# A change to a kernel

A Trainium2 kernel in raw Bass. Each change is traced through the code before it is run; then its result is given, and at the end why.

## The inputs

From the reference program:

~~~python
kernel_name = 'mk_conv_seq_d2_conv_nhwc128_r4_410a8e'
~~~

The reference program's inputs, by name, type and shape:

~~~text
x: float32 [1, 128, 128, 32]
L0_conv_ln1_w: float32 [32]
L0_conv_ln1_b: float32 [32]
L0_conv_left1: float32 [32, 32]
L0_conv_left2: float32 [32, 32]
L0_conv_right1: float32 [32, 32]
L0_conv_right2: float32 [32, 32]
L0_conv_ln2_w: float32 [32]
L0_conv_ln2_b: float32 [32]
L0_conv_out_w: float32 [32, 32]
L0_conv_gate: float32 [32, 32]
L1_conv_W_left: float32 [32, 32]
L1_conv_b_left: float32 [32]
L1_conv_W_right: float32 [32, 32]
L1_conv_b_right: float32 [32]
L1_conv_W_gate: float32 [32, 32]
L1_conv_b_gate: float32 [32]
L1_conv_W_eq: float32 [32, 32]
L1_conv_b_eq: float32 [32]
L1_conv_W_out: float32 [32, 32]
L1_conv_b_out: float32 [32]
L1_conv_ln_scale: float32 [32]
L1_conv_ln_bias: float32 [32]
~~~

## The kernel

This version passes the check below.

~~~python
import concourse.bass as bass
from concourse import mybir
from contextlib import ExitStack
P = 128
CH = 32
GRP = P // CH
CHUNKS = 8
SPC = P // CHUNKS
COLS = SPC * CH
BLK = COLS // P
EPS = 1e-5
MATS = ["left1", "right1", "left2", "right2", "gate0", "out0", "wleft", "weq", "wgate", "wright", "wout"]
VECS = ["ln1_w", "ln1_b", "ln2_w", "ln2_b", "b_left", "b_eq", "b_right", "b_gate"]
ROWS = ["ln_scale", "ln_bias", "b_out"]
SUMS1 = [(0, 1), (1, 2), (2, 3), (3, 4), (4, 6), (6, 8)]
ROOTS1 = [(0, 1), (1, 2), (2, 3), (3, 4), (4, 8)]
OWN_CENTRE = 1
ROOTS3 = [(0, 4), (4, 6), (6, 7), (7, 8)]
FINAL_AT = {8: [0, 1], 9: [2, 3]}
POOL_SQ = 5
def pair_layers(nc, x, weights, rows, out):
    fp32, bf16 = mybir.dt.float32, mybir.dt.bfloat16
    ALU, ACT, AX = mybir.AluOpType, mybir.ActivationFunctionType, mybir.AxisListType
    x_tok_dram = x[0].rearrange("s r c -> r s c")
    out_tok_dram = out[0].rearrange("s r c -> r s c")
    n_w = weights.shape[1]
    with ExitStack() as ctx:
        def sb(name, shape, dt=fp32):
            return ctx.enter_context(nc.sbuf_tensor(name, shape, dt))
        def sem(name):
            return ctx.enter_context(nc.semaphore(name))
        w_rep = sb("w_rep", [P, n_w])
        row_rep = sb("row_rep", [P, len(ROWS), CH])
        mask = sb("mask", [P, GRP, CH])
        ident = sb("ident", [P, P])
        center_blk = sb("center_blk", [P, P])
        lr_blk = sb("lr_blk", [P, GRP, 4, CH])
        gate0_blk = sb("gate0_blk", [P, P])
        out0_raw_blk = sb("out0_raw_blk", [P, P])
        out0_scaled = sb("out0_scaled", [P, CH])
        out0_blk = sb("out0_blk", [P, P])
        q_bias = sb("q_bias", [P, 1])
        leq = sb("leq", [P, CH])
        leq_blk = sb("leq_blk", [P, P])
        leq_bias = sb("leq_bias", [P, 1])
        gate1_blk = sb("gate1_blk", [P, P])
        right_blk = sb("right_blk", [P, P])
        right_bias = sb("right_bias", [P, 1])
        wout_mean = sb("wout_mean", [P, 1])
        wout_c = sb("wout_c", [P, CH])
        wout_blk = sb("wout_blk", [P, P])
        bo_mean = sb("bo_mean", [P, 1])
        bo_c = sb("bo_c", [P, 3, CH])
        bo_part = sb("bo_part", [P, 3, CH], bf16)
        bo_rows = sb("bo_rows", [P, SPC, CH], bf16)
        ones_rows = sb("ones_rows", [P, P], bf16)
        x_tok = sb("x_tok", [P, P, CH])
        xc = sb("xc", [P, P, CH])
        sq = sb("sq", [P, P, CH])
        xnT = sb("xnT", [P, CHUNKS, COLS])
        sig_lr = sb("sig_lr", [P, 3, 2 * COLS // 2])
        lr = sb("lr", [P, 2 * CH, P])
        p_sb = sb("p_sb", [P, CH, P])
        p_sq = sb("p_sq", [P, CH, P])
        acc_p = sb("acc_p", [P, 4, P])
        acc_q = sb("acc_q", [P, 2, 4, P])
        gT = sb("gT", [P, CHUNKS, COLS])
        st = sb("st", [P, 3, P])
        mean = sb("mean", [P, 2, P])
        std = sb("std", [P, 3, P])
        rstd = sb("rstd", [P, 3, P])
        eps = sb("eps", [P, 1])
        t_tok = sb("t_tok", [P, 2, SPC, CH])
        tT = sb("tT", [P, 2, COLS])
        u = sb("u", [P, 2, COLS])
        x1T = sb("x1T", [P, 3, COLS])
        x1_sum = sb("x1_sum", [P, CHUNKS, BLK])
        rsum = sb("rsum", [P, CHUNKS, BLK])
        sig1 = sb("sig1", [P, 2, COLS])
        o_a = sb("o_a", [P, 2, COLS])
        oT = sb("oT", [P, 2, COLS])
        y = lr[:, 0:CH, :].rearrange("p f s -> p (f s)").rearrange("p (s c) -> p s c", c=CH)
        yn = lr[:, CH:2 * CH, :].rearrange("p f s -> p (f s)").rearrange("p (s c) -> p s c", c=CH)
        bank = ctx.enter_context(nc.psum_tensor("bank", [P, 8, COLS], fp32))
        def vec(name):
            i = len(MATS) * CH + VECS.index(name)
            return w_rep[:, i:i + 1]
        def mat(name):
            i = MATS.index(name) * CH
            return w_rep[:, i:i + CH]
        x_in = [sem(f"x_in{c}") for c in range(CHUNKS)]
        w_in, r_in, x_out = sem("w_in"), sem("r_in"), sem("x_out")
        zeroed, consts, blks, dvw, wstep = sem("zeroed"), sem("consts"), sem("blks"), sem("dvw"), sem("wstep")
        ctr_ready, oscaled, wprod, out0_ready = sem("ctr_ready"), sem("oscaled"), sem("wprod"), sem("out0_ready")
        mean1, centred1_pool, centred1, squared1 = sem("mean1"), sem("centred1_pool"), sem("centred1"), sem("squared1")
        var1, root1, rstd1, xn_ready, xn_pool = sem("var1"), sem("root1"), sem("rstd1"), sem("xn_ready"), sem("xn_pool")
        lr_blk_ready = sem("lr_blk_ready")
        step, eps_set, warm = sem("step"), sem("eps_set"), sem("warm")
        xnT_ps, xnT_ready = sem("xnT_ps"), sem("xnT_ready")
        lr_ps, lr_sig, lr_ready = sem("lr_ps"), sem("lr_sig"), sem("lr_ready")
        tri_ps, p_ready, psq_ready = sem("tri_ps"), sem("p_ready"), sem("psq_ready")
        accq_pool, var2, root2, rstd2 = sem("accq_pool"), sem("var2"), sem("root2"), sem("rstd2")
        pool_step = sem("pool_step")
        g_ps, g_ready = sem("g_ps"), sem("g_ready")
        t0_ready, t_ready, tT_ps, tT_ready = sem("t0_ready"), sem("t_ready"), sem("tT_ps"), sem("tT_ready")
        q_ps, xT_ps, u_ready, x1_ready = sem("q_ps"), sem("xT_ps"), sem("u_ready"), sem("x1_ready")
        rs_ps, rs_ready, l_ps, g1_ps, sig1_ready = (
            sem("rs_ps"), sem("rs_ready"), sem("l_ps"), sem("g1_ps"), sem("sig1_ready"))
        oa_ready, oT_ready = sem("oa_ready"), sem("oT_ready")
        y_ps, y_ready, ysq_ready, yn_ready = sem("y_ps"), sem("y_ready"), sem("ysq_ready"), sem("yn_ready")
        var3, root3, rstd3 = sem("var3"), sem("root3"), sem("rstd3")
        scaled, final = sem("scaled"), sem("final")
        TT, Q, XT, L, G, RS, Y = 0, 1, 2, 3, 4, 5, 6
        block = ctx.enter_context(nc.Block())
        @block.sync
        def _(sp):
            for c in range(CHUNKS):
                sp.dma_start(x_tok[:, c * SPC:(c + 1) * SPC, :],
                             x_tok_dram[:, c * SPC:(c + 1) * SPC, :]).then_inc(x_in[c], 16)
            for c in range(CHUNKS):
                sp.wait_ge(final, c + 1)
                sp.dma_start(out_tok_dram[:, c * SPC:(c + 1) * SPC, :],
                             sq[:, c * SPC:(c + 1) * SPC, :]).then_inc(x_out, 16)
            sp.wait_ge(x_out, 16 * CHUNKS)
        @block.gpsimd
        def _(pool):
            nc.gpsimd.memset(mask[:], 0.0).then_inc(zeroed, 1)
            nc.gpsimd.memset(ident[:], 0.0).then_inc(zeroed, 1)
            nc.gpsimd.memset(ones_rows[:], 0.0).then_inc(zeroed, 1)
            pool.wait_ge(zeroed, 3)
            nc.gpsimd.affine_select(out=ident[:], in_=ident[:], compare_op=ALU.not_equal, fill=1.0,
                                    base=0, pattern=[[-1, P]], channel_multiplier=1).then_inc(consts, 1)
            for g in range(GRP):
                pool.wait_ge(consts, 1 + g)
                nc.gpsimd.memset(mask[g * CH:(g + 1) * CH, g, :], 1.0).then_inc(consts, 1)
            for i in range(3):
                pool.wait_ge(consts, 5 + i)
                nc.gpsimd.memset(ones_rows[i * CH:i * CH + 1, :], 1.0).then_inc(consts, 1)
            pool.wait_ge(consts, 8)
            nc.gpsimd.memset(bo_rows[3 * CH:P], 0.0).then_inc(consts, 1)
            def center(b):
                lo, hi = SUMS1[b][0] * SPC, SUMS1[b][1] * SPC
                pool.wait_ge(mean1, b + 1 - OWN_CENTRE)
                nc.gpsimd.tensor_tensor(xc[:, lo:hi, :], x_tok[:, lo:hi, :],
                                        mean[:, 0:1, lo:hi].rearrange("p a s -> p s a").to_broadcast([P, hi - lo, CH]),
                                        ALU.subtract).then_inc(centred1_pool, 1)
            def normalise1(c):
                s = slice(c * SPC, (c + 1) * SPC)
                pool.wait_ge(rstd1, next(n for n, (lo, hi) in enumerate(ROOTS1) if lo <= c < hi) + 1)
                nc.gpsimd.tensor_tensor(xc[:, s, :], xc[:, s, :],
                                        rstd[:, 0:1, s].rearrange("p a s -> p s a").to_broadcast([P, SPC, CH]),
                                        ALU.mult).then_inc(xn_pool, 1)
            def block_diagonal(dst, src):
                nc.gpsimd.tensor_tensor(dst.rearrange("p (g c) -> p g c", g=GRP),
                                        src.rearrange("p (a c) -> p a c", a=1).to_broadcast([P, GRP, CH]),
                                        mask[:], ALU.mult).then_inc(blks, 1)
            pool.wait_ge(consts, 9)
            pool.wait_ge(w_in, 16)
            nc.gpsimd.tensor_scalar(out0_scaled[:], mat("out0"), vec("ln2_w"), None, ALU.mult).then_inc(oscaled, 1)
            block_diagonal(out0_raw_blk[:], mat("out0"))
            nc.gpsimd.tensor_tensor(lr_blk[:],
                                    w_rep[:, 0:4 * CH].rearrange("p (a m c) -> p a m c", a=1, m=4)
                                    .to_broadcast([P, GRP, 4, CH]),
                                    mask[:].rearrange("p g (a c) -> p g a c", a=1).to_broadcast([P, GRP, 4, CH]),
                                    ALU.mult).then_inc(lr_blk_ready, 1)
            center(1)
            center(2)
            normalise1(1)
            center(3)
            normalise1(2)
            center(4)
            normalise1(3)
            center(5)
            block_diagonal(gate0_blk[:], mat("gate0"))
            nc.gpsimd.tensor_tensor(leq[:], mat("wleft"), mat("weq"), ALU.add).then_inc(pool_step, 1)
            nc.gpsimd.tensor_tensor(leq_bias[:], vec("b_left"), vec("b_eq"), ALU.add).then_inc(pool_step, 1)
            nc.gpsimd.tensor_scalar(right_bias[:], vec("b_right"), float(P), None, ALU.mult).then_inc(pool_step, 1)
            for c in range(4, CHUNKS):
                normalise1(c)
            pool.wait_ge(pool_step, 3)
            block_diagonal(leq_blk[:], leq[:])
            block_diagonal(gate1_blk[:], mat("wgate"))
            block_diagonal(right_blk[:], mat("wright"))
            pool.wait_ge(dvw, 1)
            block_diagonal(wout_blk[:], wout_c[:])
            for b in range(1, POOL_SQ):
                pool.wait_ge(psq_ready, b + 1)
                if b > 1:
                    pool.wait_ge(pool_step, 3 + b - 1)
                prev = p_sq[:, 0:4, :] if b == 1 else acc_q[:, 0]
                nc.gpsimd.tensor_tensor(acc_q[:, 0], prev, p_sq[:, 4 * b:4 * b + 4, :],
                                        ALU.add).then_inc(pool_step if b < POOL_SQ - 1 else accq_pool, 1)
            def normalise2(c):
                s = slice(c * SPC, (c + 1) * SPC)
                pool.wait_ge(rstd2, 1 if c < 2 else 2)
                if c >= 2:
                    pool.wait_ge(tT_ps, c - 1)
                nc.gpsimd.tensor_tensor(t_tok[:, c % 2], p_sb[:, :, s].rearrange("p e s -> p s e"),
                                        rstd[:, 1:2, s].rearrange("p a s -> p s a").to_broadcast([P, SPC, CH]),
                                        ALU.mult).then_inc(t_ready, 1)
            def times_right(c):
                pool.wait_ge(oa_ready, c + 1)
                pool.wait_ge(rs_ready, c + 1)
                if c >= 2:
                    pool.wait_ge(y_ps, c - 1)
                nc.gpsimd.tensor_tensor(oT[:, c % 2].rearrange("p (b k) -> p b k", b=BLK),
                                        o_a[:, c % 2].rearrange("p (b k) -> p b k", b=BLK),
                                        rsum[:, c:c + 1, :].rearrange("p a b -> p b a").to_broadcast([P, BLK, P]),
                                        ALU.mult).then_inc(oT_ready, 1)
            def bias3(c):
                s = slice(c * SPC, (c + 1) * SPC)
                pool.wait_ge(scaled, c + 1)
                nc.gpsimd.tensor_tensor(sq[:, s, :], yn[:, s, :], row_rep[:, 1:2, :].to_broadcast([P, SPC, CH]),
                                        ALU.add).then_inc(final, 1)
            pool.wait_ge(r_in, 16)
            normalise2(1)
            for i in range(CHUNKS + 2):
                if i >= 2:
                    times_right(i - 2)
                if i + 2 < CHUNKS:
                    normalise2(i + 2)
                for c in FINAL_AT.get(i, []):
                    bias3(c)
            for c in range(4, CHUNKS):
                bias3(c)
        @block.scalar
        def _(act):
            act.dma_start(w_rep[:], weights.rearrange("(a p) n -> a p n", a=1).to_broadcast([GRP, CH, n_w])
                          ).then_inc(w_in, 16)
            act.dma_start(row_rep[:], rows.rearrange("(a v) c -> a v c", a=1).to_broadcast([P, len(ROWS), CH])
                          ).then_inc(r_in, 16)
            def square1(b):
                lo, hi = SUMS1[b][0] * SPC, SUMS1[b][1] * SPC
                if b < OWN_CENTRE:
                    act.wait_ge(centred1, b + 1)
                else:
                    act.wait_ge(centred1_pool, b + 1 - OWN_CENTRE)
                nc.scalar.activation(sq[:, lo:hi, :], xc[:, lo:hi, :], ACT.Square).then_inc(squared1, 1)
            def root(layer, chunks, done):
                lo, hi = chunks[0] * SPC, chunks[1] * SPC
                nc.scalar.activation(std[:, layer, lo:hi], st[:, layer, lo:hi], ACT.Sqrt, scale=1.0 / CH,
                                     bias=eps[:]).then_inc(done, 1)
            def root1_of(b):
                act.wait_ge(var1, 6 if b == len(ROOTS1) - 1 else b + 1)
                root(0, ROOTS1[b], root1)
            def affine1(c):
                act.wait_ge(xnT_ps, c + 1)
                nc.scalar.activation(xnT[:, c], bank[:, c % 2], ACT.Identity, bias=vec("ln1_b"),
                                     scale=vec("ln1_w")).then_inc(xnT_ready, 1)
            def sigmoid_lr(c, h):
                j = 2 * c + h
                act.wait_ge(lr_ps, j + 1)
                if j >= 3:
                    act.wait_ge(lr_ready, j - 2)
                lo = 2 + 2 * (j % 3)
                src = bank[:, lo:lo + 2].rearrange("p b (s f) -> p (b s) f", f=4 * CH)
                nc.scalar.activation(sig_lr[:, j % 3].rearrange("p (s f) -> p s f", f=2 * CH),
                                     src[:, :, 0:2 * CH], ACT.Sigmoid).then_inc(lr_sig, 1)
            act.wait_ge(eps_set, 1)
            nc.scalar.activation(std[:, 0, 0:1], eps[:], ACT.Sqrt).then_inc(warm, 1)
            act.wait_ge(warm, 1)
            square1(0)
            root1_of(0)
            act.wait_ge(w_in, 16)
            affine1(0)
            square1(1)
            root1_of(1)
            square1(2)
            affine1(1)
            root1_of(2)
            square1(3)
            root1_of(3)
            square1(4)
            for c in range(CHUNKS):
                for h in range(2):
                    sigmoid_lr(c, h)
                if c + 2 < CHUNKS:
                    affine1(c + 2)
                if c == 0:
                    square1(5)
                if c == 1:
                    root1_of(4)
            for b in range(8):
                act.wait_ge(tri_ps, b + 1)
                src = bank[:, b].rearrange("p (e s) -> p e s", e=4)
                nc.scalar.activation(p_sb[:, 4 * b:4 * b + 4, :], src, ACT.Copy).then_inc(p_ready, 1)
                nc.scalar.activation(p_sq[:, 4 * b:4 * b + 4, :], src, ACT.Square).then_inc(psq_ready, 1)
            for c in range(CHUNKS):
                if c == 4:
                    act.wait_ge(var2, 1)
                    root(1, (0, CHUNKS), root2)
                act.wait_ge(g_ps, c + 1)
                nc.scalar.activation(gT[:, c], bank[:, c], ACT.Sigmoid).then_inc(g_ready, 1)
            def evacuate_tT(c):
                act.wait_ge(tT_ps, c + 1)
                if c >= 2:
                    act.wait_ge(q_ps, c - 1)
                nc.scalar.activation(tT[:, c % 2], bank[:, TT], ACT.Copy).then_inc(tT_ready, 1)
            def right_and_gate(c):
                act.wait_ge(rs_ps, c + 1)
                nc.scalar.activation(rsum[:, c], bank[:, RS, 0:BLK], ACT.Identity,
                                     bias=right_bias[:]).then_inc(rs_ready, 1)
                act.wait_ge(g1_ps, c + 1)
                if c >= 2:
                    act.wait_ge(oa_ready, c - 1)
                nc.scalar.activation(sig1[:, c % 2], bank[:, G], ACT.Sigmoid, bias=vec("b_gate")
                                     ).then_inc(sig1_ready, 1)
            def evacuate_y(c):
                s = slice(c * SPC, (c + 1) * SPC)
                src = bank[:, Y + c % 2].rearrange("p (s c) -> p s c", c=CH)
                act.wait_ge(y_ps, c + 1)
                nc.scalar.activation(sq[:, s, :], src, ACT.Square).then_inc(ysq_ready, 1)
                nc.scalar.activation(y[:, s, :], src, ACT.Copy).then_inc(y_ready, 1)
            def root3_of(b):
                act.wait_ge(var3, ROOTS3[b][1])
                root(2, ROOTS3[b], root3)
            for i in range(CHUNKS + 3):
                if i < CHUNKS:
                    evacuate_tT(i)
                if 0 <= i - 2 < CHUNKS:
                    right_and_gate(i - 2)
                if i == 7:
                    root3_of(0)
                if i == CHUNKS + 1:
                    root3_of(1)
                if 0 <= i - 3 < CHUNKS:
                    evacuate_y(i - 3)
            root3_of(2)
            root3_of(3)
        @block.vector
        def _(dve):
            steps = [0]
            def link(instruction):
                steps[0] += 1
                instruction.then_inc(step, 1)
                dve.wait_ge(step, steps[0])
            def mean_of(b):
                lo, hi = SUMS1[b][0] * SPC, SUMS1[b][1] * SPC
                for c in range(*SUMS1[b]):
                    dve.wait_ge(x_in[c], 16)
                link(nc.vector.tensor_reduce(mean[:, 1, lo:hi], x_tok[:, lo:hi, :], AX.X, ALU.add))
                if b < OWN_CENTRE:
                    sums = mean[:, 1:2, lo:hi].rearrange("p a s -> p s a").to_broadcast([P, hi - lo, CH])
                    nc.vector.scalar_tensor_tensor(out=xc[:, lo:hi, :], in0=sums, scalar=-1.0 / CH,
                                                   in1=x_tok[:, lo:hi, :], op0=ALU.mult, op1=ALU.add
                                                   ).then_inc(centred1, 1)
                else:
                    nc.vector.tensor_scalar(mean[:, 0, lo:hi], mean[:, 1, lo:hi], 1.0 / CH, None,
                                            ALU.mult).then_inc(mean1, 1)
            def variance1(b):
                lo, hi = SUMS1[b][0] * SPC, SUMS1[b][1] * SPC
                dve.wait_ge(squared1, b + 1)
                nc.vector.tensor_reduce(st[:, 0, lo:hi], sq[:, lo:hi, :], AX.X, ALU.add).then_inc(var1, 1)
            def inverse1(b):
                lo, hi = ROOTS1[b][0] * SPC, ROOTS1[b][1] * SPC
                dve.wait_ge(root1, b + 1)
                nc.vector.reciprocal(rstd[:, 0, lo:hi], std[:, 0, lo:hi]).then_inc(rstd1, 1)
                if b < OWN_CENTRE:
                    dve.wait_ge(rstd1, b + 1)
                    nc.vector.tensor_tensor(xc[:, lo:hi, :], xc[:, lo:hi, :],
                                            rstd[:, 0:1, lo:hi].rearrange("p a s -> p s a").to_broadcast([P, SPC, CH]),
                                            ALU.mult).then_inc(xn_ready, 1)
            def multiply_lr(c, h):
                j = 2 * c + h
                s = slice(c * SPC + h * SPC // 2, c * SPC + (h + 1) * SPC // 2)
                lo = 2 + 2 * (j % 3)
                src = bank[:, lo:lo + 2].rearrange("p b (s f) -> p (b s) f", f=4 * CH)
                dve.wait_ge(lr_sig, j + 1)
                nc.vector.tensor_tensor(lr[:, :, s].rearrange("p f s -> p s f"), src[:, :, 2 * CH:4 * CH],
                                        sig_lr[:, j % 3].rearrange("p (s f) -> p s f", f=2 * CH),
                                        ALU.mult).then_inc(lr_ready, 1)
            nc.vector.memset(eps[:], EPS).then_inc(eps_set, 1)
            dve.wait_ge(consts, 5)
            nc.vector.scalar_tensor_tensor(out=center_blk[:], in0=mask[:].rearrange("p g c -> p (g c)"),
                                           scalar=-1.0 / CH, in1=ident[:], op0=ALU.mult,
                                           op1=ALU.add).then_inc(ctr_ready, 1)
            mean_of(0)
            mean_of(1)
            variance1(0)
            inverse1(0)
            dve.wait_ge(wprod, 1)
            nc.vector.tensor_tensor(out0_blk[:].rearrange("p (g c) -> p g c", g=GRP),
                                    bank[:, 7, 0:CH].rearrange("p (a c) -> p a c", a=1).to_broadcast([P, GRP, CH]),
                                    mask[:], ALU.mult).then_inc(out0_ready, 1)
            nc.vector.tensor_copy(q_bias[:], bank[:, 7, CH:CH + 1]).then_inc(out0_ready, 1)
            mean_of(2)
            variance1(1)
            inverse1(1)
            mean_of(3)
            variance1(2)
            inverse1(2)
            mean_of(4)
            variance1(3)
            inverse1(3)
            mean_of(5)
            for c in range(CHUNKS):
                multiply_lr(c, 0)
                multiply_lr(c, 1)
                if c < 2:
                    variance1(4 + c)
                if c == 1:
                    inverse1(4)
                if c == 2:
                    dve.wait_ge(w_in, 16)
                    link(nc.vector.tensor_reduce(wout_mean[:], mat("wout"), AX.X, ALU.add))
                    link(nc.vector.tensor_scalar(wout_mean[:], wout_mean[:], 1.0 / CH, None, ALU.mult))
                    nc.vector.tensor_scalar(wout_c[:], mat("wout"), wout_mean[:], None, ALU.subtract).then_inc(dvw, 1)
                if c == 6:
                    dve.wait_ge(r_in, 16)
                    link(nc.vector.tensor_reduce(bo_mean[:], row_rep[:, 2, :], AX.X, ALU.add))
                    link(nc.vector.tensor_scalar(bo_mean[:], bo_mean[:], 1.0 / CH, None, ALU.mult))
                    link(nc.vector.tensor_scalar(bo_c[:, 0], row_rep[:, 2, :], bo_mean[:], None, ALU.subtract))
                    for i in range(3):
                        link(nc.vector.tensor_copy(bo_part[:, i], bo_c[:, i]))
                        if i < 2:
                            link(nc.vector.tensor_tensor(bo_c[:, i + 1], bo_c[:, i], bo_part[:, i], ALU.subtract))
                    for i in range(3):
                        g = slice(i * CH, (i + 1) * CH)
                        nc.vector.tensor_copy(bo_rows[g], bo_part[g, i:i + 1, :].to_broadcast([CH, SPC, CH])
                                              ).then_inc(dvw, 1)
            for b in range(1, 8):
                dve.wait_ge(p_ready, b + 1)
                prev = p_sb[:, 0:4, :] if b == 1 else acc_p[:]
                link(nc.vector.tensor_tensor(acc_p[:], prev, p_sb[:, 4 * b:4 * b + 4, :], ALU.add))
                if b > POOL_SQ:
                    dve.wait_ge(psq_ready, b + 1)
                    prev = p_sq[:, 4 * POOL_SQ:4 * POOL_SQ + 4, :] if b == POOL_SQ + 1 else acc_q[:, 1]
                    link(nc.vector.tensor_tensor(acc_q[:, 1], prev, p_sq[:, 4 * b:4 * b + 4, :], ALU.add))
            link(nc.vector.tensor_tensor(acc_p[:, 0:2], acc_p[:, 0:2], acc_p[:, 2:4], ALU.add))
            link(nc.vector.tensor_tensor(acc_p[:, 0], acc_p[:, 0], acc_p[:, 1], ALU.add))
            link(nc.vector.tensor_tensor(acc_p[:, 1], acc_p[:, 0], acc_p[:, 0], ALU.mult))
            dve.wait_ge(accq_pool, 1)
            link(nc.vector.tensor_tensor(acc_q[:, 0], acc_q[:, 0], acc_q[:, 1], ALU.add))
            link(nc.vector.tensor_tensor(acc_q[:, 0, 0:2], acc_q[:, 0, 0:2], acc_q[:, 0, 2:4], ALU.add))
            link(nc.vector.tensor_tensor(acc_q[:, 0, 0], acc_q[:, 0, 0], acc_q[:, 0, 1], ALU.add))
            nc.vector.scalar_tensor_tensor(out=st[:, 1], in0=acc_p[:, 1], scalar=-1.0 / CH, in1=acc_q[:, 0, 0],
                                           op0=ALU.mult, op1=ALU.add).then_inc(var2, 1)
            dve.wait_ge(root2, 1)
            two = 2 * SPC
            nc.vector.reciprocal(rstd[:, 1, 0:two], std[:, 1, 0:two]).then_inc(rstd2, 1)
            dve.wait_ge(rstd2, 1)
            nc.vector.tensor_tensor(t_tok[:, 0], p_sb[:, :, 0:SPC].rearrange("p e s -> p s e"),
                                    rstd[:, 1:2, 0:SPC].rearrange("p a s -> p s a").to_broadcast([P, SPC, CH]),
                                    ALU.mult).then_inc(t0_ready, 1)
            nc.vector.reciprocal(rstd[:, 1, two:P], std[:, 1, two:P]).then_inc(rstd2, 1)
            def residual0(c):
                dve.wait_ge(q_ps, c + 1)
                dve.wait_ge(g_ready, c + 1)
                link(nc.vector.scalar_tensor_tensor(out=u[:, c % 2], in0=bank[:, Q], scalar=q_bias[:], in1=gT[:, c],
                                                    op0=ALU.add, op1=ALU.mult))
                dve.wait_ge(xT_ps, c + 1)
                if c >= 3:
                    dve.wait_ge(y_ps, c - 2)
                for j in range(BLK):
                    b = slice(j * P, (j + 1) * P)
                    nc.vector.scalar_tensor_tensor(out=x1T[:, c % 3, b], in0=bank[:, XT, b], scalar=0.0,
                                                   in1=u[:, c % 2, b], op0=ALU.add, op1=ALU.add,
                                                   accum_out=x1_sum[:, c, j:j + 1]).then_inc(x1_ready, 1)
            def gated1(c):
                dve.wait_ge(l_ps, c + 1)
                dve.wait_ge(sig1_ready, c + 1)
                if c >= 2:
                    dve.wait_ge(oT_ready, c - 1)
                nc.vector.scalar_tensor_tensor(out=o_a[:, c % 2], in0=bank[:, L], scalar=leq_bias[:],
                                               in1=sig1[:, c % 2], op0=ALU.add, op1=ALU.mult).then_inc(oa_ready, 1)
            def variance3(c):
                s = slice(c * SPC, (c + 1) * SPC)
                dve.wait_ge(ysq_ready, c + 1)
                nc.vector.tensor_reduce(st[:, 2, s], sq[:, s, :], AX.X, ALU.add).then_inc(var3, 1)
            def inverse3(b):
                lo, hi = ROOTS3[b][0] * SPC, ROOTS3[b][1] * SPC
                dve.wait_ge(root3, b + 1)
                nc.vector.reciprocal(rstd[:, 2, lo:hi], std[:, 2, lo:hi]).then_inc(rstd3, 1)
            def scale3(c):
                s = slice(c * SPC, (c + 1) * SPC)
                dve.wait_ge(rstd3, next(n for n, (lo, hi) in enumerate(ROOTS3) if lo <= c < hi) + 1)
                dve.wait_ge(y_ready, c + 1)
                link(nc.vector.tensor_tensor(yn[:, s, :], y[:, s, :],
                                             rstd[:, 2:3, s].rearrange("p a s -> p s a").to_broadcast([P, SPC, CH]),
                                             ALU.mult))
                nc.vector.tensor_tensor(yn[:, s, :], yn[:, s, :], row_rep[:, 0:1, :].to_broadcast([P, SPC, CH]),
                                        ALU.mult).then_inc(scaled, 1)
            dve.wait_ge(out0_ready, 2)
            for i in range(CHUNKS + 2):
                if 0 <= i - 1 < CHUNKS:
                    residual0(i - 1)
                if 0 <= i - 2 < CHUNKS:
                    gated1(i - 2)
                if 0 <= i - 4 < CHUNKS:
                    variance3(i - 4)
                if i == 7:
                    inverse3(0)
                for c in FINAL_AT.get(i, []):
                    scale3(c)
            inverse3(1)
            variance3(6)
            scale3(4)
            inverse3(2)
            scale3(5)
            variance3(7)
            scale3(6)
            inverse3(3)
            scale3(7)
        @block.tensor
        def _(pe):
            def transpose_xn(c):
                if c < OWN_CENTRE:
                    pe.wait_ge(xn_ready, c + 1)
                else:
                    pe.wait_ge(xn_pool, c + 1 - OWN_CENTRE)
                if c >= 2:
                    pe.wait_ge(xnT_ready, c - 1)
                for j in range(BLK):
                    s = c * SPC + j * GRP
                    last = nc.tensor.transpose(bank[:, c % 2, j * P:(j + 1) * P],
                                               xc[:, s:s + GRP, :].rearrange("p s c -> p (s c)"), ident[:])
                last.then_inc(xnT_ps, 1)
            def project_lr(c):
                pe.wait_ge(xnT_ready, c + 1)
                for h in range(2):
                    j = 2 * c + h
                    if j >= 3:
                        pe.wait_ge(lr_ready, j - 2)
                    for n in range(2):
                        k = 2 * h + n
                        last = nc.tensor.matmul(bank[:, 2 + 2 * (j % 3) + n], xnT[:, c, k * P:(k + 1) * P],
                                                lr_blk[:].rearrange("p g m c -> p (g m c)"), start=True, stop=True)
                    last.then_inc(lr_ps, 1)
            pe.wait_ge(consts, 5)
            pe.wait_ge(ctr_ready, 1)
            pe.wait_ge(oscaled, 1)
            nc.tensor.matmul(bank[:, 7, 0:CH], center_blk[:], out0_scaled[:], start=True, stop=True)
            pe.wait_ge(blks, 1)
            nc.tensor.matmul(bank[:, 7, CH:CH + 1], out0_raw_blk[:], vec("ln2_b"), start=True, stop=True
                             ).then_inc(wprod, 1)
            transpose_xn(0)
            transpose_xn(1)
            pe.wait_ge(lr_blk_ready, 1)
            for c in range(CHUNKS):
                if c == 1:
                    pe.wait_ge(out0_ready, 2)
                project_lr(c)
                if c + 2 < CHUNKS:
                    transpose_xn(c + 2)
            pe.wait_ge(lr_ready, 2 * CHUNKS)
            pe.wait_ge(xnT_ready, CHUNKS)
            for e in range(CH):
                last = nc.tensor.matmul(bank[:, e // 4, (e % 4) * P:(e % 4 + 1) * P], lr[:, e, :], lr[:, CH + e, :],
                                        start=True, stop=True)
                if e % 4 == 3:
                    last.then_inc(tri_ps, 1)
            pe.wait_ge(blks, 2)
            for c in range(CHUNKS):
                pe.wait_ge(psq_ready, c + 1)
                nc.tensor.matmul(bank[:, c], gate0_blk[:], xnT[:, c], start=True, stop=True).then_inc(g_ps, 1)
            def transpose_t(c):
                if c == 0:
                    pe.wait_ge(t0_ready, 1)
                else:
                    pe.wait_ge(t_ready, c)
                pe.wait_ge(tT_ready, c) if c else pe.wait_ge(g_ready, TT + 1)
                for j in range(BLK):
                    last = nc.tensor.transpose(bank[:, TT, j * P:(j + 1) * P],
                                               t_tok[:, c % 2, j * GRP:(j + 1) * GRP, :].rearrange("p s c -> p (s c)"),
                                               ident[:])
                last.then_inc(tT_ps, 1)
            def project_q(c):
                pe.wait_ge(tT_ready, c + 1)
                if c:
                    pe.wait_ge(x1_ready, BLK * c)
                else:
                    pe.wait_ge(g_ready, XT + 1)
                nc.tensor.matmul(bank[:, Q], out0_blk[:], tT[:, c % 2], start=True, stop=True).then_inc(q_ps, 1)
                for j in range(BLK):
                    s = c * SPC + j * GRP
                    last = nc.tensor.transpose(bank[:, XT, j * P:(j + 1) * P],
                                               x_tok[:, s:s + GRP, :].rearrange("p s c -> p (s c)"), ident[:])
                last.then_inc(xT_ps, 1)
            def project_1(c):
                pe.wait_ge(x1_ready, BLK * (c + 1))
                pe.wait_ge(rs_ready, c) if c else pe.wait_ge(g_ready, RS + 1)
                nc.tensor.matmul(bank[:, RS, 0:BLK], right_blk[:], x1_sum[:, c], start=True, stop=True
                                 ).then_inc(rs_ps, 1)
                if c:
                    pe.wait_ge(sig1_ready, c)
                nc.tensor.matmul(bank[:, G], gate1_blk[:], x1T[:, c % 3], start=True, stop=True).then_inc(g1_ps, 1)
                if c:
                    pe.wait_ge(oa_ready, c)
                nc.tensor.matmul(bank[:, L], leq_blk[:], x1T[:, c % 3], start=True, stop=True).then_inc(l_ps, 1)
            def project_y(c):
                b = Y + c % 2
                if c >= 2:
                    pe.wait_ge(y_ready, c - 1)
                elif c == 0:
                    pe.wait_ge(g_ready, CHUNKS)
                nc.tensor.matmul(bank[:, b], ones_rows[:], bo_rows[:].rearrange("p s c -> p (s c)"),
                                 start=True, stop=False, skip_group_check=True)
                for j in range(BLK):
                    k = slice(j * P, (j + 1) * P)
                    nc.tensor.matmul(bank[:, b, k], x1T[:, c % 3, k], center_blk[:], start=False, stop=False,
                                     skip_group_check=True)
                pe.wait_ge(oT_ready, c + 1)
                for j in range(BLK):
                    k = slice(j * P, (j + 1) * P)
                    last = nc.tensor.matmul(bank[:, b, k], oT[:, c % 2, k], wout_blk[:], start=False,
                                            stop=j == BLK - 1, skip_group_check=True)
                last.then_inc(y_ps, 1)
            pe.wait_ge(blks, 6)
            pe.wait_ge(dvw, 4)
            pe.wait_ge(consts, 9)
            for i in range(CHUNKS + 3):
                if i < CHUNKS:
                    transpose_t(i)
                if 0 <= i - 1 < CHUNKS:
                    project_q(i - 1)
                if 0 <= i - 2 < CHUNKS:
                    project_1(i - 2)
                if 0 <= i - 3 < CHUNKS:
                    project_y(i - 3)
def kernel(**inputs):
    import numpy as _np
    import concourse.bacc as _bacc
    from concourse import mybir as _mybir
    from concourse.bass_utils import run_bass_kernel_spmd as _run
    a = {k: _np.asarray(v) for k, v in inputs.items()}
    mats = [a["L0_conv_" + n] for n in ("left1", "right1", "left2", "right2", "gate", "out_w")]
    mats += [a["L1_conv_W_" + n] for n in ("left", "eq", "gate", "right", "out")]
    vecs = [a["L0_conv_" + n] for n in ("ln1_w", "ln1_b", "ln2_w", "ln2_b")]
    vecs += [a["L1_conv_b_" + n] for n in ("left", "eq", "right", "gate")]
    rows = [a["L1_conv_ln_scale"], a["L1_conv_ln_bias"], a["L1_conv_b_out"]]
    arrays = {
        "in_x": _np.ascontiguousarray(a["x"]),
        "in_weights": _np.concatenate(mats + [v[:, None] for v in vecs], axis=1),
        "in_rows": _np.stack(rows),
    }
    nc = _bacc.Bacc("TRN2", target_bir_lowering=False, num_devices=1)
    args = [nc.dram_tensor(n, v.shape, _mybir.dt.from_np(v.dtype), kind="ExternalInput").ap()
            for n, v in arrays.items()]
    args.append(nc.dram_tensor("out", a["x"].shape, _mybir.dt.float32, kind="ExternalOutput").ap())
    pair_layers(nc, *args)
    r = _run(nc, [arrays], core_ids=[0])
    return r.results[0]["out"]
~~~

## The check

Each version is built for the chip and then run in the instruction-level simulator with its race detector on. The run must end, and the outputs must be finite and agree with the reference within bounds. A version can fail by a data race, a semaphore race, a deadlock, NaN or inf, wrong values, a read of memory that it has not written, or a refusal by the build. The simulator fills memory that was never written with NaN and refuses most reads of bytes that still belong to an earlier tile.

## Change 1, to the kernel above

~~~diff
--- before.py
+++ after.py
@@ -12,11 +12,14 @@
 MATS = ["left1", "right1", "left2", "right2", "gate0", "out0", "wleft", "weq", "wgate", "wright", "wout"]
 VECS = ["ln1_w", "ln1_b", "ln2_w", "ln2_b", "b_left", "b_eq", "b_right", "b_gate"]
 ROWS = ["ln_scale", "ln_bias", "b_out"]
-SUMS1 = [(0, 1), (1, 2), (2, 3), (3, 4), (4, 6), (6, 8)]
-ROOTS1 = [(0, 1), (1, 2), (2, 3), (3, 4), (4, 8)]
-OWN_CENTRE = 1
-ROOTS3 = [(0, 4), (4, 6), (6, 7), (7, 8)]
-FINAL_AT = {8: [0, 1], 9: [2, 3]}
+SUMS1 = [(0, 8), (8, 16), (16, 32), (32, 48), (48, 64), (64, 96), (96, 128)]
+ROOTS1 = [(0, 8), (8, 16), (16, 32), (32, 48), (48, 64), (64, 128)]
+TURNS = [(0, 8), (8, 16)] + [(16 * n, 16 * n + 16) for n in range(1, 8)]
+OWN_CENTRE = 2
+ROOTS3 = [(0, 3), (3, 5), (5, 6), (6, 7), (7, 8)]
+def holding(ranges, s):
+    return next(n for n, (lo, hi) in enumerate(ranges) if lo <= s < hi)
+FINAL_AT = {7: [0], 8: [1, 2], 9: [3, 4]}
 POOL_SQ = 5
 def pair_layers(nc, x, weights, rows, out):
     fp32, bf16 = mybir.dt.float32, mybir.dt.bfloat16
@@ -88,7 +91,7 @@
         def mat(name):
             i = MATS.index(name) * CH
             return w_rep[:, i:i + CH]
-        x_in = [sem(f"x_in{c}") for c in range(CHUNKS)]
+        x_in = [sem(f"x_in{b}") for b in range(len(SUMS1))]
         w_in, r_in, x_out = sem("w_in"), sem("r_in"), sem("x_out")
         zeroed, consts, blks, dvw, wstep = sem("zeroed"), sem("consts"), sem("blks"), sem("dvw"), sem("wstep")
         ctr_ready, oscaled, wprod, out0_ready = sem("ctr_ready"), sem("oscaled"), sem("wprod"), sem("out0_ready")
@@ -114,9 +117,8 @@
         block = ctx.enter_context(nc.Block())
         @block.sync
         def _(sp):
-            for c in range(CHUNKS):
-                sp.dma_start(x_tok[:, c * SPC:(c + 1) * SPC, :],
-                             x_tok_dram[:, c * SPC:(c + 1) * SPC, :]).then_inc(x_in[c], 16)
+            for b, (lo, hi) in enumerate(SUMS1):
+                sp.dma_start(x_tok[:, lo:hi, :], x_tok_dram[:, lo:hi, :]).then_inc(x_in[b], 16)
             for c in range(CHUNKS):
                 sp.wait_ge(final, c + 1)
                 sp.dma_start(out_tok_dram[:, c * SPC:(c + 1) * SPC, :],
@@ -139,16 +141,16 @@
             pool.wait_ge(consts, 8)
             nc.gpsimd.memset(bo_rows[3 * CH:P], 0.0).then_inc(consts, 1)
             def center(b):
-                lo, hi = SUMS1[b][0] * SPC, SUMS1[b][1] * SPC
+                lo, hi = SUMS1[b]
                 pool.wait_ge(mean1, b + 1 - OWN_CENTRE)
                 nc.gpsimd.tensor_tensor(xc[:, lo:hi, :], x_tok[:, lo:hi, :],
                                         mean[:, 0:1, lo:hi].rearrange("p a s -> p s a").to_broadcast([P, hi - lo, CH]),
                                         ALU.subtract).then_inc(centred1_pool, 1)
-            def normalise1(c):
-                s = slice(c * SPC, (c + 1) * SPC)
-                pool.wait_ge(rstd1, next(n for n, (lo, hi) in enumerate(ROOTS1) if lo <= c < hi) + 1)
-                nc.gpsimd.tensor_tensor(xc[:, s, :], xc[:, s, :],
-                                        rstd[:, 0:1, s].rearrange("p a s -> p s a").to_broadcast([P, SPC, CH]),
+            def normalise1(n):
+                lo, hi = TURNS[n]
+                pool.wait_ge(rstd1, holding(ROOTS1, lo) + 1)
+                nc.gpsimd.tensor_tensor(xc[:, lo:hi, :], xc[:, lo:hi, :],
+                                        rstd[:, 0:1, lo:hi].rearrange("p a s -> p s a").to_broadcast([P, hi - lo, CH]),
                                         ALU.mult).then_inc(xn_pool, 1)
             def block_diagonal(dst, src):
                 nc.gpsimd.tensor_tensor(dst.rearrange("p (g c) -> p g c", g=GRP),
@@ -163,20 +165,20 @@
                                     .to_broadcast([P, GRP, 4, CH]),
                                     mask[:].rearrange("p g (a c) -> p g a c", a=1).to_broadcast([P, GRP, 4, CH]),
                                     ALU.mult).then_inc(lr_blk_ready, 1)
-            center(1)
             center(2)
-            normalise1(1)
             center(3)
             normalise1(2)
             center(4)
             normalise1(3)
             center(5)
+            normalise1(4)
+            center(6)
             block_diagonal(gate0_blk[:], mat("gate0"))
             nc.gpsimd.tensor_tensor(leq[:], mat("wleft"), mat("weq"), ALU.add).then_inc(pool_step, 1)
             nc.gpsimd.tensor_tensor(leq_bias[:], vec("b_left"), vec("b_eq"), ALU.add).then_inc(pool_step, 1)
             nc.gpsimd.tensor_scalar(right_bias[:], vec("b_right"), float(P), None, ALU.mult).then_inc(pool_step, 1)
-            for c in range(4, CHUNKS):
-                normalise1(c)
+            for n in range(5, len(TURNS)):
+                normalise1(n)
             pool.wait_ge(pool_step, 3)
             block_diagonal(leq_blk[:], leq[:])
             block_diagonal(gate1_blk[:], mat("wgate"))
@@ -221,7 +223,7 @@
                     normalise2(i + 2)
                 for c in FINAL_AT.get(i, []):
                     bias3(c)
-            for c in range(4, CHUNKS):
+            for c in range(5, CHUNKS):
                 bias3(c)
         @block.scalar
         def _(act):
@@ -230,22 +232,24 @@
             act.dma_start(row_rep[:], rows.rearrange("(a v) c -> a v c", a=1).to_broadcast([P, len(ROWS), CH])
                           ).then_inc(r_in, 16)
             def square1(b):
-                lo, hi = SUMS1[b][0] * SPC, SUMS1[b][1] * SPC
+                lo, hi = SUMS1[b]
                 if b < OWN_CENTRE:
                     act.wait_ge(centred1, b + 1)
                 else:
                     act.wait_ge(centred1_pool, b + 1 - OWN_CENTRE)
                 nc.scalar.activation(sq[:, lo:hi, :], xc[:, lo:hi, :], ACT.Square).then_inc(squared1, 1)
-            def root(layer, chunks, done):
-                lo, hi = chunks[0] * SPC, chunks[1] * SPC
+            def root(layer, lo, hi, done):
                 nc.scalar.activation(std[:, layer, lo:hi], st[:, layer, lo:hi], ACT.Sqrt, scale=1.0 / CH,
                                      bias=eps[:]).then_inc(done, 1)
             def root1_of(b):
-                act.wait_ge(var1, 6 if b == len(ROOTS1) - 1 else b + 1)
-                root(0, ROOTS1[b], root1)
-            def affine1(c):
-                act.wait_ge(xnT_ps, c + 1)
-                nc.scalar.activation(xnT[:, c], bank[:, c % 2], ACT.Identity, bias=vec("ln1_b"),
+                lo, hi = ROOTS1[b]
+                act.wait_ge(var1, holding(SUMS1, hi - 1) + 1)
+                root(0, lo, hi, root1)
+            def affine1(n):
+                lo, hi = TURNS[n]
+                c, cols = lo // SPC, slice(lo % SPC * CH, ((hi - 1) % SPC + 1) * CH)
+                act.wait_ge(xnT_ps, n + 1)
+                nc.scalar.activation(xnT[:, c, cols], bank[:, c % 2, cols], ACT.Identity, bias=vec("ln1_b"),
                                      scale=vec("ln1_w")).then_inc(xnT_ready, 1)
             def sigmoid_lr(c, h):
                 j = 2 * c + h
@@ -261,25 +265,29 @@
             act.wait_ge(warm, 1)
             square1(0)
             root1_of(0)
-            act.wait_ge(w_in, 16)
-            affine1(0)
             square1(1)
             root1_of(1)
             square1(2)
+            act.wait_ge(w_in, 16)
+            affine1(0)
             affine1(1)
             root1_of(2)
             square1(3)
             root1_of(3)
+            affine1(2)
             square1(4)
+            root1_of(4)
             for c in range(CHUNKS):
-                for h in range(2):
-                    sigmoid_lr(c, h)
-                if c + 2 < CHUNKS:
-                    affine1(c + 2)
+                sigmoid_lr(c, 0)
                 if c == 0:
                     square1(5)
+                if c > 0 and c + 1 < CHUNKS:
+                    affine1(c + 2)
+                sigmoid_lr(c, 1)
+                if c == 0:
+                    square1(6)
                 if c == 1:
-                    root1_of(4)
+                    root1_of(5)
             for b in range(8):
                 act.wait_ge(tri_ps, b + 1)
                 src = bank[:, b].rearrange("p (e s) -> p e s", e=4)
@@ -288,7 +296,7 @@
             for c in range(CHUNKS):
                 if c == 4:
                     act.wait_ge(var2, 1)
-                    root(1, (0, CHUNKS), root2)
+                    root(1, 0, P, root2)
                 act.wait_ge(g_ps, c + 1)
                 nc.scalar.activation(gT[:, c], bank[:, c], ACT.Sigmoid).then_inc(g_ready, 1)
             def evacuate_tT(c):
@@ -313,20 +321,18 @@
                 nc.scalar.activation(y[:, s, :], src, ACT.Copy).then_inc(y_ready, 1)
             def root3_of(b):
                 act.wait_ge(var3, ROOTS3[b][1])
-                root(2, ROOTS3[b], root3)
+                root(2, ROOTS3[b][0] * SPC, ROOTS3[b][1] * SPC, root3)
             for i in range(CHUNKS + 3):
                 if i < CHUNKS:
                     evacuate_tT(i)
                 if 0 <= i - 2 < CHUNKS:
                     right_and_gate(i - 2)
-                if i == 7:
-                    root3_of(0)
-                if i == CHUNKS + 1:
-                    root3_of(1)
+                if i in (6, 8, 9):
+                    root3_of({6: 0, 8: 1, 9: 2}[i])
                 if 0 <= i - 3 < CHUNKS:
                     evacuate_y(i - 3)
-            root3_of(2)
             root3_of(3)
+            root3_of(4)
         @block.vector
         def _(dve):
             steps = [0]
@@ -335,9 +341,8 @@
                 instruction.then_inc(step, 1)
                 dve.wait_ge(step, steps[0])
             def mean_of(b):
-                lo, hi = SUMS1[b][0] * SPC, SUMS1[b][1] * SPC
-                for c in range(*SUMS1[b]):
-                    dve.wait_ge(x_in[c], 16)
+                lo, hi = SUMS1[b]
+                dve.wait_ge(x_in[b], 16)
                 link(nc.vector.tensor_reduce(mean[:, 1, lo:hi], x_tok[:, lo:hi, :], AX.X, ALU.add))
                 if b < OWN_CENTRE:
                     sums = mean[:, 1:2, lo:hi].rearrange("p a s -> p s a").to_broadcast([P, hi - lo, CH])
@@ -348,17 +353,17 @@
                     nc.vector.tensor_scalar(mean[:, 0, lo:hi], mean[:, 1, lo:hi], 1.0 / CH, None,
                                             ALU.mult).then_inc(mean1, 1)
             def variance1(b):
-                lo, hi = SUMS1[b][0] * SPC, SUMS1[b][1] * SPC
+                lo, hi = SUMS1[b]
                 dve.wait_ge(squared1, b + 1)
                 nc.vector.tensor_reduce(st[:, 0, lo:hi], sq[:, lo:hi, :], AX.X, ALU.add).then_inc(var1, 1)
             def inverse1(b):
-                lo, hi = ROOTS1[b][0] * SPC, ROOTS1[b][1] * SPC
+                lo, hi = ROOTS1[b]
                 dve.wait_ge(root1, b + 1)
                 nc.vector.reciprocal(rstd[:, 0, lo:hi], std[:, 0, lo:hi]).then_inc(rstd1, 1)
                 if b < OWN_CENTRE:
                     dve.wait_ge(rstd1, b + 1)
                     nc.vector.tensor_tensor(xc[:, lo:hi, :], xc[:, lo:hi, :],
-                                            rstd[:, 0:1, lo:hi].rearrange("p a s -> p s a").to_broadcast([P, SPC, CH]),
+                                            rstd[:, 0:1, lo:hi].rearrange("p a s -> p s a").to_broadcast([P, hi - lo, CH]),
                                             ALU.mult).then_inc(xn_ready, 1)
             def multiply_lr(c, h):
                 j = 2 * c + h
@@ -378,14 +383,14 @@
             mean_of(1)
             variance1(0)
             inverse1(0)
+            variance1(1)
+            inverse1(1)
+            mean_of(2)
             dve.wait_ge(wprod, 1)
             nc.vector.tensor_tensor(out0_blk[:].rearrange("p (g c) -> p g c", g=GRP),
                                     bank[:, 7, 0:CH].rearrange("p (a c) -> p a c", a=1).to_broadcast([P, GRP, CH]),
                                     mask[:], ALU.mult).then_inc(out0_ready, 1)
             nc.vector.tensor_copy(q_bias[:], bank[:, 7, CH:CH + 1]).then_inc(out0_ready, 1)
-            mean_of(2)
-            variance1(1)
-            inverse1(1)
             mean_of(3)
             variance1(2)
             inverse1(2)
@@ -393,13 +398,17 @@
             variance1(3)
             inverse1(3)
             mean_of(5)
+            variance1(4)
+            inverse1(4)
             for c in range(CHUNKS):
                 multiply_lr(c, 0)
+                if c == 0:
+                    mean_of(6)
                 multiply_lr(c, 1)
                 if c < 2:
-                    variance1(4 + c)
+                    variance1(5 + c)
                 if c == 1:
-                    inverse1(4)
+                    inverse1(5)
                 if c == 2:
                     dve.wait_ge(w_in, 16)
                     link(nc.vector.tensor_reduce(wout_mean[:], mat("wout"), AX.X, ALU.add))
@@ -488,44 +497,44 @@
                     gated1(i - 2)
                 if 0 <= i - 4 < CHUNKS:
                     variance3(i - 4)
-                if i == 7:
-                    inverse3(0)
+                if i in (6, 8):
+                    inverse3({6: 0, 8: 1}[i])
                 for c in FINAL_AT.get(i, []):
                     scale3(c)
-            inverse3(1)
+            inverse3(2)
             variance3(6)
-            scale3(4)
-            inverse3(2)
             scale3(5)
+            inverse3(3)
+            scale3(6)
             variance3(7)
-            scale3(6)
-            inverse3(3)
+            inverse3(4)
             scale3(7)
         @block.tensor
         def _(pe):
-            def transpose_xn(c):
-                if c < OWN_CENTRE:
-                    pe.wait_ge(xn_ready, c + 1)
+            def transpose_xn(n):
+                lo, hi = TURNS[n]
+                c = lo // SPC
+                if n < OWN_CENTRE:
+                    pe.wait_ge(xn_ready, n + 1)
                 else:
-                    pe.wait_ge(xn_pool, c + 1 - OWN_CENTRE)
-                if c >= 2:
-                    pe.wait_ge(xnT_ready, c - 1)
-                for j in range(BLK):
-                    s = c * SPC + j * GRP
-                    last = nc.tensor.transpose(bank[:, c % 2, j * P:(j + 1) * P],
+                    pe.wait_ge(xn_pool, n + 1 - OWN_CENTRE)
+                if n >= 3:
+                    pe.wait_ge(xnT_ready, n - 1)
+                for s in range(lo, hi, GRP):
+                    k = s % SPC * CH
+                    last = nc.tensor.transpose(bank[:, c % 2, k:k + P],
                                                xc[:, s:s + GRP, :].rearrange("p s c -> p (s c)"), ident[:])
                 last.then_inc(xnT_ps, 1)
-            def project_lr(c):
-                pe.wait_ge(xnT_ready, c + 1)
-                for h in range(2):
-                    j = 2 * c + h
-                    if j >= 3:
-                        pe.wait_ge(lr_ready, j - 2)
-                    for n in range(2):
-                        k = 2 * h + n
-                        last = nc.tensor.matmul(bank[:, 2 + 2 * (j % 3) + n], xnT[:, c, k * P:(k + 1) * P],
-                                                lr_blk[:].rearrange("p g m c -> p (g m c)"), start=True, stop=True)
-                    last.then_inc(lr_ps, 1)
+            def project_lr(c, h):
+                j = 2 * c + h
+                pe.wait_ge(xnT_ready, holding(TURNS, 8 * j) + 1)
+                if j >= 3:
+                    pe.wait_ge(lr_ready, j - 2)
+                for n in range(2):
+                    k = 2 * h + n
+                    last = nc.tensor.matmul(bank[:, 2 + 2 * (j % 3) + n], xnT[:, c, k * P:(k + 1) * P],
+                                            lr_blk[:].rearrange("p g m c -> p (g m c)"), start=True, stop=True)
+                last.then_inc(lr_ps, 1)
             pe.wait_ge(consts, 5)
             pe.wait_ge(ctr_ready, 1)
             pe.wait_ge(oscaled, 1)
@@ -539,11 +548,12 @@
             for c in range(CHUNKS):
                 if c == 1:
                     pe.wait_ge(out0_ready, 2)
-                project_lr(c)
-                if c + 2 < CHUNKS:
+                project_lr(c, 0)
+                if c + 1 < CHUNKS:
                     transpose_xn(c + 2)
+                project_lr(c, 1)
             pe.wait_ge(lr_ready, 2 * CHUNKS)
-            pe.wait_ge(xnT_ready, CHUNKS)
+            pe.wait_ge(xnT_ready, len(TURNS))
             for e in range(CH):
                 last = nc.tensor.matmul(bank[:, e // 4, (e % 4) * P:(e % 4 + 1) * P], lr[:, e, :], lr[:, CH + e, :],
                                         start=True, stop=True)
~~~

### Trace

1. The diff in order.
- Constants: `SUMS1` (7), `ROOTS1` (6) and the new `TURNS` (9) count in `s`. `OWN_CENTRE` is 2, `ROOTS3` has five ranges, `FINAL_AT` changes.
- `x_in`: seven semaphores and seven loads of `x_tok`.
- Pool: `center`, `normalise1`, their order, and the `bias3` tail from 5. Touches `xc`, `mean1`, `rstd1`, `xn_pool`, `final`.
- Scalar: `square1`, `root`, `root1_of`, column-sliced `affine1`, new order, `root3_of` at i = 6, 8, 9 and twice after. Touches banks 0 and 1, `xnT`, `std`.
- Vector: sums, variances, inverses, `mean_of(6)` inside the product loop, new layer-3 tail.
- PE: `transpose_xn(n)`, `project_lr(c, h)`, the interleave, final wait `len(TURNS)`.

2. Ranges and loads. `SUMS1` covers 0..128 without a gap. `mean_of(b)` waits `dve.wait_ge(x_in[b], 16)`, and load b writes exactly `lo:hi`, one semaphore per transfer. The Trainium skill (DMA page) says the full 16 means all data landed. Pool reads of `x_tok` follow `mean1`, raised after that wait. This closes.

3. Mean and centring. Blocks 0 and 1 increment `centred1` to 1 and 2; `square1` waits `b + 1`. Blocks 2..6 increment `mean1` to 1..5, and `center(2)`..`center(6)` wait 1..5. `square1(2)`..`square1(6)` wait `centred1_pool` 1..5. Every element of `xc` is written before it is squared.

4. Roots. `root1_of(0)` waits `holding(SUMS1, 7) + 1` = 1; b = 1, 2, 3, 4 wait 2, 3, 4, 5; b = 5 has hi − 1 = 127 and waits 7. `st[:, 0, 64:128]` comes from variances 5 and 6, so 7 is right. `normalise1(2)` waits rstd1 3, n = 3 waits 4, n = 4 waits 5, and n = 5..8 wait 6. In-place writes to `xc` follow the squares through squared1, var1, root1, rstd1.

5. Turn indices. For n = 0, columns are 0:256; for n = 1, 256:512; for n = 2, 0:512 of bank 1. PE transposes s = 0, 4 at k = 0, 128 and s = 8, 12 at k = 256, 384. For n = 8, lo = 112, c = 7, bank 1. `xn_pool` reaches 7 and n = 8 waits 8 + 1 − 2 = 7. `project_lr(c, h)` needs `holding(TURNS, 8 * j) + 1`: j = 0 gives 1, j = 1 gives 2, j = 2 and 3 give 3, j = 15 gives 9. These match the columns of `xnT` read.

6. Can layer 1 block? Vector reaches `inverse1(1)` using only scalar's first two squares and roots. Then `mean_of(2)` feeds `center(2)`. Scalar's `affine1(0)` needs `xnT_ps` 1, and PE waits only for constants, `oscaled`, `blks` and `xn_ready`. `affine1(2)` needs `xnT_ps` 3: PE does `project_lr(0, 0)`, then `transpose_xn(2)` with xn_pool 1. `root1_of(4)` waits var1 5; vector supplies it before its product loop, and `square1(4)` needs only `center(4)`. `mean_of(6)` follows `multiply_lr(0, 0)`, whose `lr_sig` 1 comes after `root1_of(4)`. `square1(6)` then gets centred1_pool 5. At c = 1 scalar does `sigmoid_lr(1, 1)` before `root1_of(5)`, and vector does both products, `variance1(6)`, then `inverse1(5)`. No cycle.

7. Middle and last trips. At c = 3, `transpose_xn(5)` needs xn_pool 4, from `normalise1(5)` after rstd1 6, reached at c = 1. At c = 6 it is `transpose_xn(8)` with `affine1(8)`; c = 7 has neither. `xnT_ready` ends at 9 = `len(TURNS)`. The out0 products in bank 7 are read before `out0_ready` 2, and PE waits for that at c = 1, before j = 2 takes banks 6 and 7.

8. Reuse of banks 0 and 1 across turns. n = 3 overwrites bank 0 after xnT_ready 2, covering turns 0 and 1. n = 4 overwrites bank 1 after 3; n = 8 waits 7, the number of affines through turn 6. Whole-bank reuse is closed.

9. Turns 0 and 1 share bank 0, which the old code never did with two consecutive turns. What keeps `affine1(0)` apart from `transpose_xn(1)`? The reader does `act.wait_ge(xnT_ps, n + 1)`, that is 1, then reads `bank[:, 0, 0:256]`. The writer waits `pe.wait_ge(xn_ready, n + 1)`, that is 2, and `if n >= 3` skips any wait on `xnT_ready`. It writes `bank[:, 0, 256:512]`. The columns differ, but the Trainium skill (PSUM page) says a TensorE write and a ScalarE read of one bank and quadrant at the same time collide even at disjoint columns, and asks for a guard by bank.

10. Is there an indirect edge? `affine1(0)` stands after `square1(2)`, which needs `center(2)`, hence `mean_of(2)`, hence vector having passed `inverse1(1)`. That orders the increment of `xn_ready` to 2 before the read, not PE's completion of the second transpose. Vector's `wprod` wait sits after `mean_of(2)`, and `wprod` is raised before `transpose_xn(0)` anyway. `root1_of(1)` depends on vector only. In the other direction nothing makes PE wait for `xnT_ready` 1. So the pair has no ordering edge. A likely schedule leaves a gap: PE can transpose while pool builds `lr_blk` and centres block 2. That distance is timing, not an edge.

11. Correction of scope: byte overlap is absent, so the hazard is a bank conflict only; a checker that compares only bytes would not see it. Other added same-bank pairs: turn 2 and later each own a bank from transpose to affine, and `lr` banks keep their `lr_ps`, `lr_sig`, `lr_ready` chain. Only bank 0's first two turns stand exposed.

12. Layer 3. Scalar at i = 6 waits var3 3; ysq 3 came from i = 5, and vector does `variance3(2)` at i = 6, then `inverse3(0)`. At i = 8, `root3_of(1)` waits var3 5, with `evacuate_y(4)` done at i = 7. At i = 9 var3 6 needs `evacuate_y(5)` from i = 8. The tail is inverse 2, variance 6, scale 5, inverse 3 (after var3 7), scale 6, variance 7, inverse 4, scale 7. Scale order is 0..7 and pool follows with 0; 1, 2; 3, 4; 5..7. Pool's `times_right` precedes `bias3` in each trip, so PE is fed. No deadlock, and each `scale3` has its range of `rstd`.

13. Weighing. Counts, values and liveness close. What remains is bank 0: scalar reads turn 0 with only `xnT_ps` 1 held, while PE may write turn 1 with only `xn_ready` 2 held. If the race check works by bank and by ordering, this fails whatever the timing; if it compares bytes or actual overlap, the version passes. The forecast is a PSUM bank conflict, with real doubt because of the disjoint columns and the likely gap in time.

Verdict before the run: it fails with a data race (chance of passing: 45 in 100).

### Result

The version failed with a data race.

~~~text
PsumBankConflict: PSUM bank conflict (core 0): Activation READ(bank) and the earlier PE WRITE(bank) both use PSUM bank 0, partitions 0-31, and nothing orders them: the earlier instruction is PE instruction #6 and engine Activation is only synchronized with PE instructions through #4.
Prior Instruction I-808 :  PE Matmult out=[dt.float32@bank_set+384:[[4096, 128], [1, 128]]] in=[dt.float32@ident_set:[[128, 128], [1, 128]], dt.float32@xc_set+384:[[4096, 128], [1, 128]]] start_tensor_calc=True stop_tensor_calc=True is_transpose=True tile_size=(128, 128) tile_position=(0, 0)  update:S[xnT_ps]++1
Current Instruction I-237 : ACT Activation wait:S[xnT_ps]>=1 out=[dt.float32@xnT_set:[[4096, 128], [1, 256]]] in=[dt.float32@bank_set:[[4096, 128], [1, 256]], dt.float32@w_rep_set+353:[[360, 128], [1, 1]], dt.float32@w_rep_set+352:[[360, 128], [1, 1]], 0] func=ActivationFunctionType.Identity  update:S[xnT_ready]++1
~~~

## Trying a fix

Steps 9 and 10 found this fault. PE instruction #6 is the second transpose of turn 1, at `bank_set+384`. The activation is `affine1(0)`, reading columns 0 to 255. Its `S[xnT_ps]>=1` covers PE only through #4, turn 0's last transpose. A count of 2 is needed.

~~~diff
--- before.py
+++ after.py
@@ -249,5 +249,5 @@
                 lo, hi = TURNS[n]
                 c, cols = lo // SPC, slice(lo % SPC * CH, ((hi - 1) % SPC + 1) * CH)
-                act.wait_ge(xnT_ps, n + 1)
+                act.wait_ge(xnT_ps, max(n + 1, OWN_CENTRE))
                 nc.scalar.activation(xnT[:, c, cols], bank[:, c % 2, cols], ACT.Identity, bias=vec("ln1_b"),
                                      scale=vec("ln1_w")).then_inc(xnT_ready, 1)
~~~

Turn 0's read now follows both transposes of bank 0; later turns keep their counts, and `transpose_xn(3)` still waits for `xnT_ready` 2. No cycle arises: PE issues `transpose_xn(1)` before any wait on `xnT_ready`, and scalar supplies `root1_of(1)` before `affine1(0)`. The early stop may have hidden a fault in the reordered layer 3, but its recounted waits close. Chance of passing: 92 in 100.

The patched version passed the check.

The run confirms that with `affine1(0)` held to `xnT_ps` 2 the version passes, reordered layer 3 included; the patched version was not run on a chip. This cures the fault. It gives up the overlap of turn 0's affine with turn 1's transposes, so the first affine no longer starts on turn 0 alone. The other place is PE: `transpose_xn(1)` could wait for `xnT_ready` 1 instead.

## Why change 1 failed

The deciding rule is the race check's: accesses by two engines to one PSUM bank and 32-partition quadrant need an order, even when they share no byte. Before the change, chunk 1 went to bank 1, and the rewrite of bank 0 by chunk 2 waited for `xnT_ready` 1.

The Trainium skill's PSUM page says a TensorE write and a ScalarE read of one bank and quadrant at once raise `PSUM_COLLISION` and corrupt reads, disjoint columns included. A chip is harmed if they overlap. `square1(2)` before `affine1(0)` likely kept them apart in time, but it does not order the read after PE's second transpose; whether the two overlap on a chip was not tried.

The trace in hindsight. The forecast of a race was right. Steps 9 and 10 decided it and hold. Step 13 left open whether the check "works by bank and by ordering"; the message settles that with "nothing orders them", for columns that do not meet. Likely timing therefore gave no protection. The trace named no second fault. The failing run stopped too early to test its closures of counts, roots and layer 3; the patched version ran through them and passed.

To carry over. When a PSUM tile's fill is split into smaller turns, recheck the bank index and the reuse wait per turn: a reader of one turn's columns needs an order against the next turn's TensorE write to the same bank and 32-partition quadrant, even at disjoint columns.
